# A change to a kernel

A Trainium2 kernel in raw Bass. Each change is traced through the code before it is run; then its result is given, and at the end why.

## The inputs

From the reference program:

~~~python
kernel_name = 'mk_seq_preln_d2_jaxref_r8_4c7b14'
~~~

The reference program's inputs, by name, type and shape:

~~~text
L0_attn_z: float32 [4, 1024, 128]
L0_attn_W_qkv: float32 [384, 128]
L0_ffn_w_gate: float32 [352, 128]
L0_ffn_w_up: float32 [352, 128]
L0_ffn_w_down: float32 [128, 352]
L1_attn_w_qkv: float32 [384, 128]
L1_attn_w_out: float32 [128, 128]
L1_attn_b_out: float32 [128]
L1_ffn_router_w: float32 [128, 8]
L1_ffn_w1: float32 [8, 128, 512]
L1_ffn_w2: float32 [8, 512, 128]
L1_ffn_bias: float32 [1, 1, 128]
~~~

## The kernel

This version passes the check below. Parts that the changes do not touch are left out, as marked.

~~~python
from contextlib import ExitStack
import numpy as np
import concourse.bass as bass
from concourse import mybir
F32 = mybir.dt.float32
BF16 = mybir.dt.bfloat16
I32 = mybir.dt.int32
U32 = mybir.dt.uint32
ALU = mybir.AluOpType
ACT = mybir.ActivationFunctionType
AX = mybir.AxisListType
B, N, D = 4, 1024, 128
H, DH = 16, 8
P = 128
TOK = B * N
T = TOK // P
TB = N // P
CH = 512
NCH = TOK // CH
TC = CH // P
HG = 4
G = B * H // HG
VH = DH + 1
VW = 32
PARTS = 3
KR = PARTS * PARTS * DH
SCALE = float(DH) ** -0.5
I = 352
# ... lines 29 to 42 left out
        self.engine, self.sem, self.n = engine, sem, 0
# ... lines 44 to 51 left out
class Program:
    def __init__(self, nc, ctx):
# ... lines 54 to 56 left out
        self.identb = ctx.enter_context(nc.sbuf_tensor("identb", [P, P], BF16))
# ... lines 58 to 61 left out
        self.kr = nc.dram_tensor("k_rot_parts", [PARTS, B * D, N], BF16, kind="Internal").ap()
        self.taken = nc.dram_tensor("tokens_taken", [SLOTS, D], F32, kind="Internal").ap()
        self.made = nc.dram_tensor("tokens_made", [SLOTS, D], F32, kind="Internal").ap()
def load_phase(p, x):
    nc = p.nc
    with ExitStack() as c:
# ... lines 68 to 71 left out
        def _(sp):
            xv = x.rearrange("b (t p) d -> p (b t) d", p=P)
            for b in range(B):
                sp.dma_start(p.X[:, b * TB:(b + 1) * TB, :], xv[:, b * TB:(b + 1) * TB, :]).then_inc(s_x, 16)
            sp.wait_ge(s_x, 16 * B)
        @block.gpsimd
        def _(pool):
            ch = Chain(pool, s_c)
            ch.inc(pool.memset(p.ident[:, :], 0.0))
            ch.inc(pool.memset(p.identb[:, :], 0.0))
            ch.link(pool.memset(p.maskb[:, :], MASKED))
            for m in (p.ident, p.identb):
# ... lines 84 to 87 left out
def norm_steps(p, dve, ch, stats, mv, rstd, out, s_std):
# ... lines 89 to 95 left out
    at = ch.n
# ... lines 97 to 102 left out
    return at, first
NORM_AT = 2 * T + 1
NORM_OUT = NORM_AT + 2
def norm_sqrt(act, sem, at, rstd, s_std):
    act.wait_ge(sem, at)
    act.activation(rstd[:, :], rstd[:, :], ACT.Sqrt).then_inc(s_std, 1)
def project_phase(p, w_qkv, rotary, stacks):
    nc = p.nc
    tag = "p0_" if rotary is None else "p1_"
    kinds = 4 if rotary is not None else 2
    RING = 3
    STORES = 6
    with ExitStack() as c:
# ... lines 116 to 124 left out
        if rotary is not None:
# ... lines 126 to 137 left out
        dst = [p.qs, p.ks, p.qr, p.kr]
        units = [(ci, k) for ci in range(NCH) for k in range(kinds)]
        U = len(units)
        KEPT = 1 if rotary is None else 5
        order = [("x", 0)]
        for ci in range(NCH):
            if ci + 1 < NCH:
                order.append(("x", ci + 1))
            order.append(("v", ci))
        use = {what: n for n, what in enumerate(order)}
# ... lines 148 to 150 left out
        def _(pe):
# ... lines 152 to 155 left out
            def bank(u):
# ... lines 157 to 159 left out
            def turn(ci):
                to = bank(use["x", ci])
                for i in range(TC):
                    pe.wait_ge(s_d, NORM_OUT + ci * TC + i)
                    ins = pe.transpose(to[:, i * P:(i + 1) * P], xn[:, ci * TC + i, :], p.ident[:, :])
# ... lines 165 to 167 left out
            for ci in range(NCH):
# ... lines 169 to 180 left out
                to = bank(use["v", ci])
                for t in range(TC):
                    ins = pe.matmul(to[:, t * P:(t + 1) * P], xt[:, ci * CH + t * P:ci * CH + (t + 1) * P],
# ... lines 184 to 186 left out
        def _(act):
            act.wait_ge(s_wt, 1)
            if rotary is None:
# ... lines 190 to 192 left out
            else:
                act.activation(w[:, 0:3, :], psQ[0][:, 0, 0:3 * D].rearrange("p (c e) -> p c e", c=3),
                               ACT.Copy).then_inc(s_wk, 1)
                for k in range(2):
                    src = psQ[0][:, 0, k * D:(k + 1) * D].rearrange("p (a two) -> p a two", two=2)
                    to = w[:, 3 + k, :].rearrange("p (a two) -> p a two", two=2)
                    act.activation(to[:, :, 0:1], src[:, :, 1:2], ACT.Copy).then_inc(s_wk, 1)
                    act.activation(to[:, :, 1:2], src[:, :, 0:1], ACT.Copy).then_inc(s_wk, 1)
# ... lines 201 to 204 left out
            def keep_values(ci):
                act.wait_ge(s_t, use["v", ci] + 1)
                b, at = ci * CH // N, ci * CH % N // P
                act.activation(stacks.values[:, b * HG:(b + 1) * HG, at:at + TC, :].rearrange("p g t w -> p t g w"),
                               psT[use["v", ci] % 2][:, :].rearrange("p (t g w) -> p t g w", t=TC, g=HG),
# ... lines 210 to 217 left out
            for u, (ci, k) in enumerate(units):
# ... lines 219 to 233 left out
            second_part(U - 1)
        @block.vector
        def _(dve):
            ch = Chain(dve, s_d)
            norm_steps(p, dve, ch, stats, mv, rstd, xn, s_std)
            if rotary is not None:
                dve.wait_ge(s_tab, 32)
            def rotate(u, at):
# ... lines 242 to 245 left out
                dve.tensor_tensor(rot[:, u % RING, :], psQ[u % RING][:, 0, :], tab[:, 0, at:at + CH],
                                  ALU.mult).then_inc(s_mul, 1)
                dve.tensor_tensor(rot2[:, :], psQ[u % RING][:, 1, :], tab[:, 1, at:at + CH], ALU.mult).then_inc(s_mul, 1)
# ... lines 249 to 256 left out
            for u, (ci, k) in enumerate(units):
# ... lines 258 to 261 left out
            take_rest(U - 1)
        @block.gpsimd
        def _(pool):
            if rotary is None:
                stacks.clear(pool)
            for u in range(U):
# ... lines 268 to 275 left out
        def _(sp):
            sp.dma_start(raw[:, :, :], w_qkv.rearrange("(t p) d -> p t d", p=P)).then_inc(s_w, 16)
            if rotary is not None:
# ... lines 279 to 283 left out
            SHARE = -(-len(first_group) // (U - AFTER))
            for u, (ci, k) in enumerate(units):
                b, at = ci * CH // N, ci * CH % N
                sp.wait_ge(s_p2, u + 1)
                sp.dma_start(dst[k][:, b * D:(b + 1) * D, at:at + CH].rearrange("j p n -> p j n"),
                             part[:, u % STORES, :, :]).then_inc(s_st[u % STORES], 16)
                if u >= AFTER:
# ... lines 291 to 294 left out
                    for to, src in first_group[:SHARE]:
                        sp.dma_start(to, src).then_inc(stacks.s_ld[0], 16)
                    del first_group[:SHARE]
            for i in range(STORES):
                sp.wait_ge(s_st[i], 16 * len(range(i, U, STORES)))
class Stacks:
    def __init__(self, p, c, tag, sources, sets, shifted):
# ... lines 302 to 305 left out
        self.values = c.enter_context(nc.sbuf_tensor(f"{tag}values", [P, G, TB, HG * DH], F32))
        self.v = [c.enter_context(nc.sbuf_tensor(f"{tag}v{i}", [P, TB, HG, VH], F32)) for i in range(sets)]
# ... lines 308 to 312 left out
    def clear(self, pool):
        for i in range(self.sets):
            for n, stack in enumerate(self.stacks):
# ... lines 316 to 320 left out
    def copies(self, st, g):
        todo = []
        for n, (stack, src) in enumerate(zip(self.stacks, self.sources)):
            rows = src.rearrange("a (g h d) n -> a g h d n", h=HG, d=DH)
            for i in range(PARTS):
                for j in range(PARTS):
                    at = (i * PARTS + j) * DH
                    todo.append((stack[st][at:at + DH, :, :],
# ... lines 329 to 333 left out
def softmax_phase(p, O, stacks):
    nc = p.nc
    SETS = stacks.sets
    UNITS = 2 * (TB // 2) * HG
    QUADS = UNITS // HG
    LOAD = stacks.LOAD
    (q, k), v, s_ld = stacks.stacks, stacks.v, stacks.s_ld
    MMS = HG * TB * 2
    LEAD = 2 * HG
    with ExitStack() as c:
# ... lines 344 to 347 left out
        pr = [sb(f"probs{i}", [P, HG, 2, CH]) for i in range(2)]
        mh = sb("max_of_halves", [P, HG * TB, 2])
        nm = sb("negated_max", [P, HG * TB])
        ra = sb("rest_of_max", [HG * TB, P])
        shp = sb("shift_parts", [HG * TB, PARTS, P], BF16)
        psS = [c.enter_context(nc.psum_tensor(f"psS{i}", [P, 2, CH], F32)) for i in range(2)]
        psM = [c.enter_context(nc.psum_tensor(f"psM{i}", [P, CH], F32)) for i in range(3)]
        psO = c.enter_context(nc.psum_tensor("psO", [P, CH], F32))
        s_sh = sem("shift_loaded")
        s_s, s_e = sem("scores_made"), sem("exps_done")
        s_av, s_ev = sem("quads_summed"), sem("sums_kept")
# ... lines 359 to 367 left out
        def _(pe):
            pe.sem_inc(s_av, 2)
            def max_mm(st, m, base):
                pe.wait_ge(s_r, base + (m if m > 2 else min(m + 1, 2)))
                pe.matmul(psM[m % 3][:, :], q[st][:, m // (2 * TB), m // 2 % TB * P:(m // 2 % TB + 1) * P],
                          k[st][:, m // (2 * TB), m % 2 * CH:(m % 2 + 1) * CH],
                          start=True, stop=True).then_inc(s_m, 1)
            assert MMS == 2 * UNITS
            def max_turn(count):
                pe.wait_ge(s_mc, count)
                pe.transpose(psM[TURN][0:HG * TB, 0:P], nm[:, :], p.ident[:, :]).then_inc(s_m, 1)
            def av(st, quad, half):
                cq, jp = quad // (TB // 2), quad % (TB // 2)
                for h in range(HG):
                    ins = pe.matmul(psO[VW * h:VW * h + VH, :], v[st][:, 2 * jp + half, h, :],
                                    pr[quad % 2][:, h, half, :], start=(jp == 0 and half == 0),
                                    stop=(jp == TB // 2 - 1 and half == 1), skip_group_check=True)
                if half == 1:
                    ins.then_inc(s_av, 1)
            def exp_group(gi, st, following, ahead, loaded=None):
                for u in range(UNITS):
                    quad, h = u // HG, u % HG
                    cq, jp = quad // (TB // 2), quad % (TB // 2)
                    if u == 0:
                        pe.wait_ge(s_sh, (gi + 1) * (16 * PARTS))
                    pe.wait_ge(s_e, gi * UNITS + (u + 1))
                    for jj in range(2):
                        j = 2 * jp + jj
                        ins = pe.matmul(psS[u % 2][:, jj, :], k[st][:, h, j * P:(j + 1) * P],
                                        q[st][:, h, cq * CH:(cq + 1) * CH], start=True, stop=True)
                    ins.then_inc(s_s, 1)
                    if quad < QUADS - 1:
                        turn = [(following, LEAD + 2 * u + n, (gi + 1) * READS) for n in range(2) if following is not None]
                    else:
                        if h == 0 and ahead is not None:
                            pe.wait_ge(s_ld[ahead], loaded)
                        turn = [(ahead, m, (gi + 2) * READS) for m in ((0, 1), (2,), (3,), (4,))[h] if ahead is not None]
                    for x in turn[:1]:
                        max_mm(*x)
                    if u >= HG and h in (1, 2):
                        before = quad - 1
                        if u == HG + 1:
                            pe.wait_ge(stacks.s_v, gi + 1)
                        if h == 1:
                            pe.wait_ge(s_e, gi * UNITS + (quad * HG + 2))
                            if before % (TB // 2) == 0:
                                pe.wait_ge(s_ev, gi * 2 + (before // (TB // 2) + 1))
# ... lines 415 to 417 left out
                    if u == UNITS - HG - 1 and following is not None:
                        max_turn(gi + 2)
                if ahead is not None:
                    for m in range(5, LEAD):
                        max_mm(ahead, m, (gi + 2) * READS)
                pe.wait_ge(s_e, gi * UNITS + (UNITS + 2))
                av(st, QUADS - 1, 0)
                av(st, QUADS - 1, 1)
# ... lines 426 to 440 left out
        @block.scalar
        def _(act):
            act.sem_inc(s_e, 2)
            act.sem_inc(s_ev, 1)
            def keep(gi, cq):
                act.wait_ge(s_av, gi * QUADS + ((cq + 1) * (TB // 2) + 2))
                act.activation(O[:, bass.ds(gi, 1), cq * CH:(cq + 1) * CH], psO[:, :].unsqueeze(1),
                               ACT.Copy).then_inc(s_ev, 1)
            def group(gi, first=False):
                for u in range(UNITS):
                    quad, h = u // HG, u % HG
                    if h == 0:
                        act.wait_ge(s_av, gi * QUADS + (quad + 1))
                    act.wait_ge(s_s, gi * UNITS + (u + 1))
                    act.activation(pr[quad % 2][:, h, :, :], psS[u % 2][:, :, :], ACT.Exp, scale=SCALE).then_inc(s_e, 1)
                    if u == 1 and not first:
                        keep(gi - 1, 1)
                    if u == (TB // 2) * HG + 3:
                        keep(gi, 0)
            group(0, True)
            with act.Fori(0, G - 1) as i:
                group(i + 1)
            keep(G - 1, 1)
        @block.vector
        def _(dve):
            dve.memset(psO[:, :], 0.0).then_inc(s_oz, 1)
            dve.sem_inc(s_r, 2)
            def group(g, first=False):
                if not first:
                    dve.wait_ge(s_mc, g)
                for m in range(MMS):
                    dve.wait_ge(s_m, g * READS + (m + 1))
                    dve.tensor_reduce(mh[:, m // 2, m % 2:m % 2 + 1], psM[m % 3][:, :], AX.X, ALU.max).then_inc(s_r, 1)
                dve.wait_ge(s_r, g * READS + (MMS + 2))
                dve.tensor_reduce(nm[:, :], mh[:, :, :], AX.X, ALU.max, negate=True).then_inc(s_mc, 1)
                dve.wait_ge(s_m, g * READS + READS)
                if not first:
                    dve.wait_ge(s_sh, g * (16 * PARTS))
                tp = psM[TURN][0:HG * TB, 0:P]
                dve.tensor_copy(shp[:, 0, :], tp).then_inc(s_shp, 1)
                dve.wait_ge(s_shp, g * 3 + 1)
                dve.tensor_tensor(ra[:, :], tp, shp[:, 0, :], ALU.subtract).then_inc(s_r, 1)
                dve.wait_ge(s_r, g * READS + (READS + 2))
                dve.tensor_copy(shp[:, 1, :], ra[:, :]).then_inc(s_shp, 1)
                dve.wait_ge(s_shp, g * 3 + 2)
                dve.tensor_tensor(shp[:, 2, :], ra[:, :], shp[:, 1, :], ALU.subtract).then_inc(s_shp, 1)
            group(0, True)
            with dve.Fori(0, G - 1) as i:
                group(i + 1)
        @block.gpsimd
        def _(pool):
            def fill(st, g):
                pool.wait_ge(s_av, g * QUADS + (2 - (SETS - 1) * QUADS))
                stacks.fill(pool, st, g)
            with pool.Fori(1, G // SETS) as i:
                for st in range(SETS):
                    fill(st, i * SETS + st)
            fill(0, G - 1)
        @block.sync
        def _(sp):
            def shift(st, g):
                sp.wait_ge(s_shp, g * 3 + 3)
                for j in range(PARTS):
                    sp.dma_start(q[st][KR + j:KR + j + 1, :, :].rearrange("o h (t n) -> o (h t) n", t=TB),
                                 shp[:, j, :]).then_inc(s_sh, 16)
            def over(g):
                sp.wait_ge(s_av, g * QUADS + (QUADS + 2))
            for st in range(1, SETS):
                stacks.load(sp, st, st)
            shift(0, 0)
            with sp.Fori(0, (G - 1) // SETS - 1) as i:
                for s in range(SETS):
                    shift((s + 1) % SETS, i * SETS + (s + 1))
                    over(i * SETS + s)
                    stacks.load(sp, s, i * SETS + (s + SETS))
            last = G - 1 - SETS
            shift(1, last + 1)
            over(last)
            stacks.load(sp, 0, G - 1)
            shift(2, last + 2)
# ... lines 521 to 528 stand in the diff
        upto = NDEN * (n + 1) // QUADS
        for h in range(HG):
            seq.append(("num", n, h))
            share = d + (upto - d) // (HG - h) if n < QUADS - 1 or h == HG - 1 else d + 1
            seq += [("den", x // TB, x % TB) for x in range(d, share)]
            d = share
# ... lines 535 to 542 stand in the diff
            return c.enter_context(nc.sbuf_tensor(name, shape, dt))
        def sem(name):
            return c.enter_context(nc.semaphore(name))
        pr = [sb(f"cprobs{i}", [P, HG, 2, CH]) for i in range(2)]
        ex = [sb(f"exps{i}", [P, 2, CH]) for i in range(2)]
        psS = [c.enter_context(nc.psum_tensor(f"cpsS{i}", [P, 2, CH], F32)) for i in range(3)]
        psO = [c.enter_context(nc.psum_tensor(f"cpsO{i}", [P, CH], F32)) for i in range(2)]
        s_ds = sem("exps_summed")
        s_s, s_e = sem("cscores_made"), sem("cexps_done")
        s_av, s_ev = sem("cquads_summed"), sem("csums_kept")
        s_oz = sem("psO_cleared")
        block = c.enter_context(nc.Block())
        def first_column(cq, j):
            return max(0, j - TC * cq) * P
        @block.tensor
# ... lines 558 to 571 stand in the diff
                pe.wait_ge(s_ld[st], loaded)
                for u, (kind, x, y) in enumerate(seq):
                    pe.wait_ge(s_e, gi * U + (u if u > 2 else min(u + 1, 2)))
                    if kind == "den":
                        for kh in range(2):
# ... lines 577 to 592 stand in the diff
                        n, half = summed[u]
                        if n == 0 and half == 0:
# ... lines 595 to 602 stand in the diff
                for s in range(2):
                    group(s, i * 2 + s, i * LOAD + LOAD)
        @block.scalar
        def _(act):
            act.sem_inc(s_e, 2)
            def group(gi):
                for u, (kind, x, y) in enumerate(seq):
                    if kind == "num" and y == 0:
                        act.wait_ge(s_av, gi * QUADS + (x + 1))
                    if kind == "den":
                        act.wait_ge(s_ds, gi * NDEN + (x * TB + y + 1))
                    act.wait_ge(s_s, gi * U + (u + 1))
# ... lines 615 to 623 stand in the diff
        def _(dve):
            for i in range(2):
                dve.memset(psO[i][:, :], 0.0).then_inc(s_oz, 1)
# ... lines 627 to 633 stand in the diff
            def group(gi, first=False):
                for u, (kind, x, y) in enumerate(seq):
                    if kind == "den":
                        dve.wait_ge(s_e, gi * U + (u + 3))
                        dve.tensor_reduce(den[:, bass.ds(gi * NDEN + (y * HG + x), 1)], ex[y % 2][:, :, :],
                                          AX.XY, ALU.add).then_inc(s_ds, 1)
                    if (kind, x, y) == ("num", 1, 0) and not first:
                        keep(gi - 1, 1)
                    if (kind, x, y) == ("num", 3, 0):
                        keep(gi, 0)
            group(0, True)
            with dve.Fori(0, G - 1) as i:
                group(i + 1)
            keep(G - 1, 1)
        @block.gpsimd
        def _(pool):
            with pool.Fori(1, G // 2) as i:
                for st in range(2):
                    pool.wait_ge(s_av, i * (2 * QUADS) + (2 + (st - 1) * QUADS))
                    stacks.fill(pool, st, i * 2 + st)
        @block.sync
        def _(sp):
            stacks.load(sp, 1, 1)
            with sp.Fori(0, G // 2 - 1) as i:
                for s in range(2):
                    sp.wait_ge(s_av, i * (2 * QUADS) + ((s + 1) * QUADS + 2))
                    stacks.load(sp, s, i * 2 + (s + 2))
def turned_sums(pe, p, O, t, bank):
    for hg in range(HG):
        ins = pe.transpose(bank[:, hg * P:(hg + 1) * P], O[:, t // TB * HG + hg, t % TB * P:(t % TB + 1) * P],
                           p.ident[:, :])
    return ins
def merge0_phase(p, O):
    nc = p.nc
    RING = 4
    with ExitStack() as c:
        rd = c.enter_context(nc.sbuf_tensor("m0_rden", [P, RING, H], F32))
        y = c.enter_context(nc.sbuf_tensor("m0_y", [P, RING, H, DH], F32))
        ps = [c.enter_context(nc.psum_tensor(f"m0_ps{i}", [P, CH], F32)) for i in range(RING)]
        s_t = c.enter_context(nc.semaphore("sums_turned"))
        s_d = c.enter_context(nc.semaphore("dve_steps"))
        s_y = c.enter_context(nc.semaphore("sums_divided"))
        block = c.enter_context(nc.Block())
        @block.tensor
        def _(pe):
            for t in range(T):
                if t >= RING:
                    pe.wait_ge(s_y, t - RING + 1)
                turned_sums(pe, p, O, t, ps[t % RING]).then_inc(s_t, 1)
        @block.vector
        def _(dve):
            ch = Chain(dve, s_d)
            for t0 in range(0, T, 2):
                for t in (t0, t0 + 1):
                    dve.wait_ge(s_t, t + 1)
                    v = ps[t % RING][:, :].rearrange("p (h w) -> p h w", w=VW)
                    n = ch.inc(dve.reciprocal(rd[:, t % RING, :], v[:, :, DH]))
                dve.wait_ge(s_d, n)
                for t in (t0, t0 + 1):
                    v = ps[t % RING][:, :].rearrange("p (h w) -> p h w", w=VW)
                    dve.tensor_tensor(y[:, t % RING, :, :], v[:, :, 0:DH], bc(rd[:, t % RING, :], DH),
                                      ALU.mult).then_inc(s_y, 1)
                dve.wait_ge(s_y, t0 + 2)
                for t in (t0, t0 + 1):
                    ch.inc(dve.tensor_tensor(p.X[:, t, :], p.X[:, t, :],
                                             y[:, t % RING, :, :].rearrange("p h d -> p (h d)"), ALU.add))
def round_fp4(dve, ch, v, amax, rs, magic):
    ch.link(dve.tensor_reduce(amax, v, AX.X, ALU.max, apply_absolute_value=True))
    ch.link(dve.tensor_scalar(amax, amax, 1.0 / 6.0, 1e-12, ALU.mult, ALU.max))
    ch.link(dve.reciprocal(rs, amax))
    ch.link(dve.tensor_scalar(rs, rs, NUDGE, None, ALU.mult))
    ch.link(dve.tensor_tensor(v, v, bc(rs, QB), ALU.mult))
    ch.link(dve.tensor_scalar(magic.bitcast(I32), v.bitcast(I32), EXP_BITS, None, ALU.bitwise_and))
    ch.link(dve.tensor_scalar(magic, magic, 1.0, HALF_MAGIC, ALU.max, ALU.mult))
    ch.link(dve.tensor_tensor(v, v, magic, ALU.add))
    return dve.tensor_tensor(v, v, magic, ALU.subtract)
def quantise(dve, ch, v, amax, rs, magic):
    ch.link(round_fp4(dve, ch, v, amax, rs, magic))
    return dve.tensor_tensor(v, v, bc(amax, QB), ALU.mult)
def ffn_phase(p, w_gate, w_up, w_down, stacks):
    nc = p.nc
    XC = 8
    HC = TC
# ... lines 717 to 719 left out
    with ExitStack() as c:
# ... lines 721 to 750 left out
        for n in range(NH + LEAD):
            if n < NH:
                steps += [("x", n), ("g", n)]
            if n >= LEAD:
                steps.append(("d", n - LEAD))
# ... lines 756 to 765 left out
        def _(sp):
            sp.dma_start(rawd[:, :], w_down).then_inc(s_w, 16)
            for k, w in enumerate((w_gate, w_up)):
                sp.dma_start(raw[:, 3 * k:3 * k + 2, :], w[0:2 * P, :].rearrange("(t q) d -> q t d", q=P)).then_inc(s_w, 16)
            sp.wait_ge(s_z, 2)
            for k, w in enumerate((w_gate, w_up)):
# ... lines 772 to 862 left out
        def _(pe):
            pe.wait_ge(s_wq, 1)
            for j, (at, w) in enumerate(FC):
                ins = pe.transpose(psU[0][0:w, j * P:(j + 1) * P], rawd[:, at:at + w], p.ident[:, :])
            ins.then_inc(s_wt, 1)
            pe.wait_ge(s_wq, 2)
            for k in range(2):
                for j, (at, w) in enumerate(FC):
                    ins = pe.transpose(psG[k][:, at:at + w], raw[0:w, 3 * k + j, :], p.ident[0:w, 0:w])
                ins.then_inc(s_wt, 1)
            def bank(u):
# ... lines 874 to 876 left out
            def down(t):
# ... lines 878 to 880 left out
                for j, (at, w) in enumerate(FC):
# ... lines 882 to 884 left out
            for kind, n in steps:
                if kind == "x":
                    pe.wait_ge(s_xq, n * HC // XC + 1)
                    to = bank(use["x", n])
                    for i in range(HC):
                        ins = pe.transpose(to[:, i * P:(i + 1) * P], xn[:, n * HC + i, :], p.ident[:, :])
# ... lines 891 to 901 left out
                else:
                    pe.wait_ge(s_hq, n + 1)
                    for i in range(HC + 1):
                        if i < HC:
                            t = n * HC + i
                            to = bank(use["d", t])
                            for j, (at, w) in enumerate(FC):
                                ins = pe.transpose(to[0:w, j * P:(j + 1) * P], hid[:, n % RING, i, at:at + w],
# ... lines 910 to 913 left out
def merge1_phase(p, O, den, w_out, b_out):
    nc = p.nc
    RING = 2
    with ExitStack() as c:
        rd = c.enter_context(nc.sbuf_tensor("m1_rden", [P, G * HG * TB], F32))
# ... lines 919 to 922 left out
        psO = [c.enter_context(nc.psum_tensor(f"m1_psO{i}", [P, CH], F32)) for i in range(RING)]
# ... lines 924 to 942 left out
        def _(dve):
# ... lines 944 to 948 left out
            rv = rd[:, :].rearrange("p (b a t h) -> p b t a h", b=B, a=HG, t=TB)
            def add_out(ci):
                dve.wait_ge(s_o, ci + 1)
                xs = p.X[:, ci * TC:(ci + 1) * TC, :].rearrange("p t d -> p (t d)")
                dve.tensor_tensor(xs, xs, psX[ci % RING][:, :], ALU.add).then_inc(s_x, 1)
            for t in range(T):
                dve.wait_ge(s_t, t + 1)
                r = rv[:, t // TB, t % TB, :, :].unsqueeze(3).broadcast_to([P, HG, HG, DH])
                dve.tensor_tensor(y[:, t, :].rearrange("p (a h d) -> p a h d", a=HG, d=DH),
                                  psO[t % RING][:, :].rearrange("p (a h w) -> p a h w", a=HG, w=VW)[:, :, :, 0:DH], r,
                                  ALU.mult).then_inc(s_y, 1)
                if t % TC == TC - 1 and t >= 2 * TC:
                    add_out(t // TC - 2)
# ... lines 962 to 973 left out
        def _(pe):
            def finish(ci):
                pe.wait_ge(s_y, (ci + 1) * TC)
                if ci >= RING:
                    pe.wait_ge(s_yk, ci - RING + 1)
                for i in range(TC):
                    ins = pe.transpose(psY[ci % RING][:, i * P:(i + 1) * P], y[:, ci * TC + i, :], p.ident[:, :])
# ... lines 981 to 984 left out
                for i in range(TC):
# ... lines 986 to 988 left out
            for t in range(T):
                if t >= RING:
                    pe.wait_ge(s_y, t - RING + 1)
                turned_sums(pe, p, O, t, psO[t % RING]).then_inc(s_t, 1)
                if t == TC:
# ... lines 994 to 996 left out
                if t % TC == TC - 1 and t >= TC:
                    finish(t // TC - 1)
            finish(NCH - 1)
def route_phase(p, xn, slots, weights, router):
    nc = p.nc
    TE = T * E
    with ExitStack() as c:
# ... lines 1004 to 1017 left out
        which = sb("r_which", [P, T, 8], U32)
        whichf = sb("r_whichf", [P, 2, T])
        hot = sb("r_hot", [P, 2, T, E])
        before = sb("r_before", [P, 2, T, E])
# ... lines 1022 to 1043 left out
        def _(pe):
            pe.wait_ge(s_w, 16)
            def logits(ci):
                pe.wait_ge(s_xt, ci + 1)
                for t in range(ci * TC, (ci + 1) * TC):
# ... lines 1049 to 1051 left out
            for t in range(T):
                pe.wait_ge(s_d, NORM_OUT + t)
                if t % TC == 0 and t >= 2 * TC:
                    pe.wait_ge(s_xt, t // TC - 1)
                ins = pe.transpose(psT[t // TC % 2][:, t % TC * P:(t % TC + 1) * P], xn[:, t, :], p.ident[:, :])
                if t % TC == TC - 1:
                    ins.then_inc(s_tr, 1)
                    if t > TC:
                        logits(t // TC - 1)
# ... lines 1061 to 1067 left out
        def _(act):
# ... lines 1069 to 1073 left out
            act.activation(ex[:, :, :], ex[:, :, :], ACT.Exp).then_inc(s_ex, 1)
# ... lines 1075 to 1112 left out
def expert_phase(p, xn, slots, weights, w1, w2, bias, out):
    nc = p.nc
    NS = 2 * E
    with ExitStack() as c:
# ... lines 1117 to 1122 left out
        xe = [sb(f"e_x{i}", [P, TC, D]) for i in range(2)]
        xet = [sb(f"e_xt{i}", [P, CAP]) for i in range(2)]
        ht = [sb(f"e_ht{i}", [P, FE, CAP]) for i in range(2)]
        ye = [sb(f"e_y{i}", [P, TC, D]) for i in range(2)]
# ... lines 1127 to 1161 left out
        def _(sp):
            sp.dma_start(bt[:, :], bias.rearrange("a b d -> (a b) d").broadcast_to([P, D])).then_inc(s_b, 16)
            def tokens(st, s, turned=None):
                if turned is not None:
# ... lines 1166 to 1168 left out
            def widening(st, e, widened=None):
                if widened is not None:
                    sp.wait_ge(s_h, widened)
                sp.dma_start(a[st][:, :], w1[e, :, :]).then_inc(s_w1[st], 16)
            def narrowing(st, e, narrowed=None):
                if narrowed is not None:
# ... lines 1175 to 1180 left out
            def step(st, s, e, following):
                if following is not None:
# ... lines 1183 to 1214 left out
        def _(pe):
            def turn(st, s, loads, first=False):
# ... lines 1217 to 1219 left out
                for t in range(TC):
                    ins = pe.transpose(psT[st][:, t * P:(t + 1) * P], xe[st][:, t, :], p.ident[:, :])
                ins.then_inc(s_t, 1)
            def hidden(st, s, loads):
                pe.wait_ge(s_w1[st], loads * 16)
                pe.wait_ge(s_xk, s + 1)
                for f2 in range(2):
                    pe.wait_ge(s_g, s * 2 + (f2 + 1))
                    for f in range(2):
                        at = (2 * f2 + f) * P
                        ins = pe.matmul(psH[f2][:, f, :], a[st][:, at:at + P], xet[st][:, :], start=True, stop=True)
                    ins.then_inc(s_h, 1)
            def down(st, s, loads, first=False):
# ... lines 1233 to 1236 left out
                for t in range(TC):
# ... lines 1238 to 1276 left out
        def _(dve):
# ... lines 1278 to 1282 left out
            def keep_y(st, s, stores=None):
                dve.wait_ge(s_y, s + 1)
                if stores is not None:
# ... lines 1286 to 1312 left out
def build(nc, ins, outs):
    (z, w_qkv0, w_gate, w_up, w_down, w_qkv1, w_out, b_out, router, w1, w2, bias, cos, sin) = ins
    with ExitStack() as ctx:
# ... lines 1316 to 1324 left out
        with ExitStack() as c0:
            stacks = Stacks(p, c0, "rotary_", (p.qs, p.ks, p.qr, p.kr), 2, False)
            ffn_phase(p, w_gate, w_up, w_down, stacks)
            project_phase(p, w_qkv1, (cos, sin), stacks)
            with ExitStack() as c:
                O = c.enter_context(nc.sbuf_tensor("sums1", [P, G, N], F32))
                den = c.enter_context(nc.sbuf_tensor("den", [P, G * HG * TB], F32))
# ... lines 1332 to 1356 left out
    ins = [nc.dram_tensor(n, a.shape, mybir.dt.from_np(a.dtype), kind="ExternalInput").ap() for n, a in arrays.items()]
# ... lines 1358 to 1361 left out
~~~

## The check

Each version is built for the chip and then run in the instruction-level simulator with its race detector on. The run must end, and the outputs must be finite and agree with the reference within bounds. A version can fail by a data race, a semaphore race, a deadlock, NaN or inf, wrong values, a read of memory that it has not written, or a refusal by the build. The simulator fills memory that was never written with NaN and refuses most reads of bytes that still belong to an earlier tile. The race detector takes semaphore waits and drains, with what follows from them, as order. Queue order serves between TensorE's matmuls and transposes, except in the row-tile case below; on another engine it does not order a compute instruction's write after an earlier compute instruction's read, whatever the distance. It also counts as data races, when nothing orders them, two engines on one PSUM bank and 32-partition quadrant, reads included; two matmuls from different row tiles of one tiling mode into one bank and quadrant; and two Pool instructions in which different Q7 cores both read or both write the same 16 partitions, the cores being counted from each operand's start partition. A wait on an engine's compute instruction covers its earlier compute instructions. Most reads of SBUF or PSUM bytes last written under another tensor's name are refused, padding included.

## Change 1, to the kernel above

~~~diff
--- before.py
+++ after.py
@@ -521,8 +521,13 @@
             shift(0, last + 3)
 def causal_phase(p, O, den, stacks):
     nc = p.nc
-    pairs = [(cq, jp) for cq in range(2) for jp in range((cq + 1) * (TB // 4))]
-    QUADS = len(pairs)
+    quads = []
+    for cq in range(2):
+        quads += [(cq, [[(j, 0, 0)], [(j + 1, 1, 0)]]) for j in range(0, TC * cq, 2)]
+        j = TC * cq
+        quads.append((cq, [[(j, 0, 0)], [(j + 1, 1, 0), (j + 3, 1, CH - P)]]))
+        quads.append((cq, [[(j + 2, 0, 0)]]))
+    QUADS = len(quads)
     NDEN = HG * TB
     seq, d = [], 0
     for n in range(QUADS):
@@ -535,8 +540,8 @@
     U = len(seq)
     assert U % 3 == 2 and QUADS % 2 == 0
     at = {s: n for n, s in enumerate(seq)}
-    summed = {at["num", n + 1, half + 1]: (n, half) for n in range(QUADS - 1) for half in range(2)}
-    summed.update({U - 2: (QUADS - 1, 0), U - 1: (QUADS - 1, 1)})
+    summed = {at["num", n + 1, half + 1]: (n, half) for n in range(QUADS - 1) for half in range(len(quads[n][1]))}
+    summed[U - 2] = (QUADS - 1, 0)
     LOAD, v, s_ld = stacks.LOAD, stacks.v, stacks.s_ld
     with ExitStack() as c:
         def sb(name, shape, dt=F32):
@@ -558,14 +563,15 @@
         def _(pe):
             pe.sem_inc(s_av, 2)
             def av(st, n, half):
-                cq, jp = pairs[n]
-                j = 2 * jp + half
-                a = first_column(cq, j)
-                for h in range(HG):
-                    ins = pe.matmul(psO[cq][VW * h:VW * h + VH, a:CH], v[st][:, j, h, :],
-                                    pr[n % 2][:, h, half, a:CH], start=(j == 0),
-                                    stop=(j == TC * (cq + 1) - 1), skip_group_check=True)
-                if half == 1:
+                cq, halves = quads[n]
+                for i, (j, bank, to) in enumerate(halves[half]):
+                    a = first_column(cq, j)
+                    last = n == QUADS - 1 or quads[n + 1][0] != cq
+                    for h in range(HG):
+                        ins = pe.matmul(psO[cq][VW * h:VW * h + VH, a:CH], v[st][:, j, h, :],
+                                        pr[n % 2][:, h, bank, to:to + CH - a], start=(j == 0), stop=last,
+                                        skip_group_check=True)
+                if half == len(halves) - 1:
                     ins.then_inc(s_av, 1)
             def group(st, gi, loaded):
                 q, k, qr, kr = (s[st] for s in stacks.stacks)
@@ -577,16 +583,15 @@
                             ins = pe.matmul(psS[u % 3][:, kh, :], q[:, x, y * P:(y + 1) * P],
                                             k[:, x, kh * CH:(kh + 1) * CH], start=True, stop=True)
                     else:
-                        cq, jp = pairs[x]
-                        a = first_column(cq, 2 * jp)
-                        for jj in range(2):
-                            j = 2 * jp + jj
-                            diagonal = first_column(cq, j) if j >= TC * cq else None
-                            ins = pe.matmul(psS[u % 3][:, jj, a:CH], kr[:, y, j * P:(j + 1) * P],
+                        cq, halves = quads[x]
+                        for j, bank, to in sum(halves, []):
+                            a = first_column(cq, j)
+                            diagonal = j >= TC * cq
+                            ins = pe.matmul(psS[u % 3][:, bank, to:to + CH - a], kr[:, y, j * P:(j + 1) * P],
                                             qr[:, y, cq * CH + a:(cq + 1) * CH], start=True,
-                                            stop=diagonal is None, skip_group_check=True)
-                            if diagonal is not None:
-                                ins = pe.matmul(psS[u % 3][:, jj, diagonal:diagonal + P], p.identb[:, :],
+                                            stop=not diagonal, skip_group_check=True)
+                            if diagonal:
+                                ins = pe.matmul(psS[u % 3][:, bank, to:to + P], p.identb[:, :],
                                                 p.maskb[:, :], start=False, stop=True, skip_group_check=True)
                     ins.then_inc(s_s, 1)
                     if u in summed:
@@ -595,8 +600,8 @@
                             pe.wait_ge(stacks.s_v, gi + 1)
                         if half == 0:
                             pe.wait_ge(s_e, gi * U + (at["num", n, HG - 1] + 3))
-                            if pairs[n][1] == 0:
-                                pe.wait_ge(s_ev, gi * 2 + (pairs[n][0] + 1))
+                            if n == 0 or quads[n - 1][0] != quads[n][0]:
+                                pe.wait_ge(s_ev, gi * 2 + (quads[n][0] + 1))
                         av(st, n, half)
             pe.wait_ge(s_oz, 2)
             with pe.Fori(0, G // 2) as i:
@@ -615,9 +620,11 @@
                     if kind == "den":
                         act.activation(ex[y % 2][:, :, :], psS[u % 3][:, :, :], ACT.Exp, scale=SCALE).then_inc(s_e, 1)
                     else:
-                        a = first_column(pairs[x][0], 2 * pairs[x][1])
-                        act.activation(pr[x % 2][:, y, :, a:CH], psS[u % 3][:, :, a:CH], ACT.Exp,
-                                       scale=SCALE).then_inc(s_e, 1)
+                        lone = len(quads[x][1]) == 1
+                        width = CH - first_column(quads[x][0], quads[x][1][0][0][0])
+                        banks, columns = (1, width) if lone else (2, CH)
+                        act.activation(pr[x % 2][:, y, 0:banks, 0:columns], psS[u % 3][:, 0:banks, 0:columns],
+                                       ACT.Exp, scale=SCALE).then_inc(s_e, 1)
             with act.Fori(0, G) as i:
                 group(i)
         @block.vector
@@ -627,7 +634,7 @@
             dve.sem_inc(s_ds, 2)
             dve.sem_inc(s_ev, 2)
             def keep(gi, cq):
-                last = max(n for n in range(QUADS) if pairs[n][0] == cq)
+                last = max(n for n in range(QUADS) if quads[n][0] == cq)
                 dve.wait_ge(s_av, gi * QUADS + (last + 3))
                 dve.tensor_copy(O[:, bass.ds(gi, 1), cq * CH:(cq + 1) * CH],
                                 psO[cq][:, :].unsqueeze(1)).then_inc(s_ev, 1)
~~~

### Trace

1. Hunks in order.
 - `pairs` becomes `quads`, a list of (cq, halves), each entry (j, bank, to). `QUADS` is taken from it.
 - `summed` is keyed by `len(quads[n][1])`. The last quad now has one entry, at `U - 2`.
 - `av` loops over the entries of a half. It touches `psO[cq]`, `v[st]`, `pr`, and the place of the `s_av` increment.
 - The score matmuls write `psS[u % 3][:, bank, to:...]` and the mask goes at `to`.
 - The `s_ev` wait condition is rewritten.
 - The Exp on the scalar engine gets new ranges of `psS` and `pr`.
 - `keep` uses `quads` for `last`.

2. The counts, with TC=4, TB=8, CH=512, HG=4. For cq=0 the quads are 0: [(0,0,0)], [(1,1,0),(3,1,384)], and 1: [(2,0,0)]. For cq=1 they are 2: j=0,1; 3: j=2,3; 4: [(4,0,0)], [(5,1,0),(7,1,384)]; 5: [(6,0,0)]. So `QUADS` = 6, which is even, and `NDEN` = 32, `U` = 24 + 32 = 56, with 56 % 3 = 2. Both asserts hold. The old list also had 2 + 4 = 6, so all `gi * QUADS` waits keep their scale.

3. The tail of `seq`. After n=4, `upto` is 32*5//6 = 26. For n=5 the first three heads take one den each (26, 27, 28), and head 3 takes 29, 30, 31. So `at["num", 5, 3]` = 52, and steps 53, 54, 55 are dens 29, 30, 31. Den 31 is head x=3, y=7, at u = U-1 = 55.

4. Are all score columns written before Exp reads them? Quad 0 writes bank 0 0:512 (a=0), bank 1 0:384 for j=1 (a=128), and 384:512 for j=3 (a=384). Exp reads 2 banks by 512, all of it written. Quad 4 has the same widths. Quads 2 and 3 have a=0 and fill both banks. Quad 1 writes bank 0 0:256; `lone` gives `width` = 512 - 256 = 256 and one bank. Quad 5 gives the same through `first_column(1, 6)` = 256. `pr` is read back at `to:to + CH - a`, inside what Exp wrote. This closes on the ranges.

5. Two starts in one bank: in bank 1, does j=3's `start=True` damage j=1? The Trainium skill's PSUM page says the first-matmul flag clears bits over the whole 2 KiB bank and not the data, and that a later non-first matmul overwrites where the bit is clear. After j=3's start, only j=3's mask follows, on 384:512, whose bits j=3 itself has just set. The mask of j=1, on 0:128, was accumulated before that start, because the list order is 0, 1, 3 with each mask directly after its score. The values are right. The mask at `to` is the first 128 columns from `a`, which is the diagonal block.

6. `psO` accumulation. For cq=0 the order is j = 0, 1, 3, 2. `start=(j == 0)` covers 0:512 in quadrant h, and the later ones add onto 128:, 384: and 256:. The sum is order-free apart from rounding. Each head has its own quadrant, and K starts at partition 0 throughout, so no row-tile conflict arises. Output width CH - a equals the moving width.

7. Waits before `av`. Half 0 waits `s_e >= gi*U + at["num", n, HG-1] + 3`. With the initial 2, that is the Exp of the quad's last head finished, and it covers half 1 as well. For n=5 the bound is gi*56 + 55, Exp 52 done, while PE stands at step 54. That Exp needs nothing later than step 52, so no cycle forms. The `s_ev` condition fires at n=0 (bound 2gi+1) and n=2 (bound 2gi+2), the same places as before. `keep` has `last` = 1 and 5, waiting gi*6+4 and gi*6+8, which are quads 1 and 5 complete.

8. Increments of `s_av`: one per quad, on the last half. Quad 1 increments at `num 2, head 1`; the scalar engine's wait for x=3 is gi*6+4, reached in time. For quad 5, `summed[U - 2] = (QUADS - 1, 0)` and `len(halves) - 1` = 0, so the increment is made at step 54. Formerly it was on (5, 1) at step U-1 = 55, after the step's score matmuls.

9. Who uses the full quad count to mean that the group is over? The sync engine does: `sp.wait_ge(s_av, i * (2 * QUADS) + ((s + 1) * QUADS + 2))`, then `stacks.load(sp, s, i * 2 + (s + 2))`. For i=0, s=0 that is `s_av >= 8`: initial 2 plus the six quads of group 0. The load then writes set 0 for group 2.

10. Does PE still read set 0 after that increment? At step 54 the loop issues den 30's scores, then `av(st, 5, 0)` raises `s_av` to 8. At step 55 it waits `s_e >= 55`, Exp 52 done, then issues two matmuls with `q[:, 3, 7*128:8*128]` and `k[:, 3, kh*512:(kh+1)*512]`, where `q, k, qr, kr = (s[st] for s in stacks.stacks)`, st = 0. These reads come after the signalling matmul, so the wait on `s_av` does not cover them.

11. Could another edge order them? `copies` walks `zip(self.stacks, self.sources)` and targets `stack[st][at:at + DH, :, :]`, so `q` and `k` of the set are among those rewritten, all columns of each head. The body of `load` is left out, but its call passes only the engine, set and group, and the printed wait in front is the only one naming progress of this phase. DMA and PE share no queue. The wait at step 55 on `s_e` was already met by step 54's own wait (also gi*56 + 55), so it supplies no order from the DMA either. Nothing orders the DMA's write after the read by den 31. The same holds for every loaded group: s=0 and s=1, i from 0 to 6.

12. Is the pool's refill of `v` hit too? `stacks.fill` waits on quad completion, and step 55 reads no `v`; that closes, since quad 5's matmuls precede the increment. `pr` is likewise read only by `av`. The end of the phase is not concerned, as the last two groups are followed by no load.

13. Weighing. The packing of diagonal blocks, the masks and the counts hold. The fault is that moving quad 5's only half to U-2 signals the group's end one step early: den 31's matmuls still read `q` and `k` of the set while the sync engine may reload it. The race detector goes by order and not by timing, so this shows as a write-after-read race between the DMA and TensorE, first at group 0's set 0. A data race is the forecast.

Verdict before the run: it fails with a data race (chance of passing: 4 in 100).

### Result

The version failed with a data race.

~~~text
RaceCondition: Single-core race (core 0)
WRITE(rotary_stack0_0) without proper synchronization with prior op READ(rotary_stack0_0) which is PE instruction #3903, but this WRITE is only synchronized with PE instructions through #3901. The current op is SDMA packets on HWDGE queue of SP (qSPDynamicHW) engines 0,1,2,3,4,5,6,7 (#469 on engine 0).
Prior Instruction I-7147 :  PE Matmult out=[dt.float32@cpsS1_set+512:[[1024, 128], [1, 512]]] in=[dt.bfloat16@rotary_stack1_0_set+3584:[[4096, 128], [1, 512]], dt.bfloat16@rotary_stack0_0_set+3968:[[4096, 128], [1, 128]]] start_tensor_calc=True stop_tensor_calc=True tile_size=(128, 128) tile_position=(0, 0)  update:S[cscores_made]++1
Current Instruction I-8404 :  SP DMACopy out=[dt.bfloat16@rotary_stack0_0_set:[[4096, 8], [1024, 4], [1, 1024]], R64[SP_bcreg0_lo:SP_bcreg0_hi]] in=[dt.bfloat16@q_parts_set:R[SP_tmp_8402][[1024, 8], [8192, 4], [1, 1024]], R64[SP_bcreg0_lo:SP_bcreg0_hi]] queue=qSPDynamicHW mode=Copy oob_is_err=True cce_op=AluOpType.bypass single_packet=False ant_dge_precooked=True  update:S[stacks_loaded0]+=16
~~~

## Trying a fix

Steps 8 to 11 found this: PE #3903 (I-7147) reads rotary_stack0_0 at 3968 = 3*1024 + 7*128, den 31's second matmul, while I-8404's wait covers only #3901. Quad 5's `s_av` increment must follow den 31's matmuls, so its `summed` key must be `U - 1`.

~~~diff
--- before.py
+++ after.py
@@ -542,5 +542,5 @@
     at = {s: n for n, s in enumerate(seq)}
     summed = {at["num", n + 1, half + 1]: (n, half) for n in range(QUADS - 1) for half in range(len(quads[n][1]))}
-    summed[U - 2] = (QUADS - 1, 0)
+    summed[U - 1] = (QUADS - 1, 0)
     LOAD, v, s_ld = stacks.LOAD, stacks.v, stacks.s_ld
     with ExitStack() as c:
~~~

At step 55 both den 31 matmuls now precede `av(st, 5, 0)`, so the eighth count of `s_av` covers every read of the set. The count per group stays 6. The wait for Exp 52 is already met at step 55, and step 55 itself needs no count from quad 5, so no deadlock should form. The remaining risk is a fault in the packed banks that the race hid, which steps 4 and 5 make unlikely. Chance of passing: 93 in 100.

The patched version passed the check.

The pass confirms that the existing `s_av` wait orders the reload behind den 31's reads; nothing was run on a chip. It cures the fault. All of the packing stays; given up is only the earlier place, step `U - 2`, of the last quad's matmuls. The key did not have to be `U - 1`: an added sync-engine wait on `s_s` for all `U` counts of the group would be another place to mend, which was not run.

## Why change 1 failed

The deciding rule is the check's: a wait on an engine's compute instruction covers that instruction and its earlier compute instructions, and no later one. Before the change `U - 1: (QUADS - 1, 1)` put the signal behind den 31's reads. The Trainium skill's TensorE page says that matmuls complete in program order, so by that page the repair orders these reads on the chip too; there the failing version leaves a real write-after-read hazard, with wrong scores possible.

The trace in hindsight. Steps 8 to 11 decided it and hold. The counts recount the same: `QUADS` 6, `U` 56, last steps 53 to 55 for dens 29 to 31, first load in the loop at `s_av` 8. Step 11 leaned on the left-out body of `load`; the message settles that nothing in it orders the write. Step 12 puts the wait in `stacks.fill`; the wait that is printed is `pool.wait_ge(s_av, ...)` in front of that call. What `fill` writes is left out, so the closing on `v` rests on that body too; the patched version reports nothing there. The packing of steps 4 to 6 stays whole in the patched version, which passed.

To carry over. When a change moves the instruction that carries a completion count to an earlier step, list every later access on that engine to buffers which waiters on the count will overwrite, every later write to buffers which they will read, and in PSUM every later access, reads included, to a bank and 32-partition quadrant which they will touch. Each of these needs another wait that orders it, or the count must stay behind it.
